# A change to a kernel

A Trainium2 kernel in raw Bass. Each change is traced through the code before it is run; then its result is given, and at the end why.

## The inputs

The reference program's inputs, by name, type and shape:

~~~text
L0_attn_hidden_states: float32 [4, 1024, 256]
L0_attn_Wq: float32 [256, 256]
L0_attn_bq: float32 [256]
L0_attn_Wk: float32 [256, 256]
L0_attn_bk: float32 [256]
L0_attn_Wv: float32 [256, 256]
L0_attn_bv: float32 [256]
L0_attn_Wo: float32 [256, 256]
L0_attn_bo: float32 [256]
L0_attn_emb_rel_k: float32 [1, 9, 16]
L0_attn_emb_rel_v: float32 [1, 9, 16]
L0_ffn_gate_w: float32 [256, 8]
L0_ffn_gate_b: float32 [8]
L0_ffn_w1: float32 [8, 256, 1024]
L0_ffn_w3: float32 [8, 256, 1024]
L0_ffn_w2: float32 [8, 1024, 256]
~~~

## The kernel

This version passes the check below. Parts that the changes do not touch are left out, as marked.

~~~python
import concourse.bass as bass
from concourse import mybir
from contextlib import ExitStack
F32 = mybir.dt.float32
BF16 = mybir.dt.bfloat16
F16 = mybir.dt.float16
ALU = mybir.AluOpType
ACT = mybir.ActivationFunctionType
AX = mybir.AxisListType
P = 128
NB, L, E = 4, 1024, 256
H, D = 16, 16
T = NB * L
NT = T // P
TB = L // P
KC = E // P
CH = 512
NC = T // CH
CT = CH // P
W = 4
NM = 2 * W + 1
# ... lines 22 to 29 stand in the diff
FC = F // P
TS = 2 * P
XE = E + 4
NS = 2 * T // TS + X - 1
N_ZERO = NS * TS // P // 6
FAR = -1e30
# ... lines 36 to 43 stand in the diff
def scratch(nc):
    def dram(name, shape, dt):
        return nc.dram_tensor(name, shape, dt, kind="Internal").ap()
    return dict(
        xn=dram("xn_rows", [T, E], F32),
        q=dram("q_rows", [T, E], F32),
# ... lines 50 to 61 stand in the diff
        def ps(name, shape, dt=F32):
            return ctx.enter_context(nc.psum_tensor("a_" + name, shape, dt))
        def sem(name):
            return ctx.enter_context(nc.semaphore("a_" + name))
# ... lines 66 to 70 left out
        relk = sb("relk", [P, NM])
# ... lines 72 to 77 left out
        std = sb("std", [P, CT])
        rstd = sb("rstd", [P, CT])
# ... lines 80 to 88 stand in the diff
        krow = sb("krow", [P, CT, E])
        pT = ps("pT", [P, 2, CH])
        pqk = ps("pqk", [P, 2 * KC, CH])
        pv = ps("pv", [P, 2, CH])
        w_in, const_ok, x_in = sem("w_in"), sem("const_ok"), sem("x_in")
# ... lines 94 to 107 stand in the diff
            body(0, 0, 0)
            body(1, 1, 0)
# ... lines 110 to 114 left out
        with nc.Block() as block:
            @block.sync
            def _(sp):
                sp.dma_start(xt[:], x_v[0]).then_inc(x_in, 16)
                for n, src in (("q", Wq), ("k", Wk), ("v", Wv)):
                    sp.dma_start(w[n][:], src.rearrange("(k p) e -> p k e", p=P)).then_inc(w_in, 16)
# ... lines 121 to 126 stand in the diff
                                 allow_slow_non_contiguous=True).then_inc(w_in, 16)
                sp.dma_start(gw[:], gate_w.rearrange("(k p) e -> p k e", p=P)).then_inc(w_in, 16)
                sp.dma_start(gb[:], gate_b.rearrange("(o e) -> o e", o=1).broadcast_to([P, X])).then_inc(w_in, 16)
                sp.wait_ge(const_ok, 1)
                for a in (dr["k"], dr["v"]):
                    for r in (0, W + T):
                        sp.dma_start(a[r:r + W, :], zpad[:]).then_inc(st_pad, 16)
                def put_xn(n):
                    sp.wait_ge(xn_ok, n + 1)
                    sp.dma_start(rows_view(dr["xn"])[n], xn[:]).then_inc(st_xn, 16)
                    if not isinstance(n, int) or n + 1 < NC:
# ... lines 138 to 150 stand in the diff
                    sp.wait_ge(v_out, n + 1)
                    sp.dma_start(rows_view(dr["v"], W)[n], vrow[:]).then_inc(st_v, 16)
                    sp.dma_start(rows_view(dr["vx"])[n], vx[:].rearrange("p i h v -> p i (h v)")).then_inc(st_v, 16)
                    sp.wait_ge(krow_ok, n + 1)
# ... lines 155 to 161 stand in the diff
                put_xn(0)
                chunks(sp, chunk)
                sp.wait_ge(st_pad, 64)
# ... lines 165 to 174 stand in the diff
                nc.gpsimd.memset(vx[:, :, :, D:D + 1], 1.0).then_inc(const_ok, 1)
                nc.gpsimd.memset(hmask[:], 1.0).then_inc(const_ok, 1)
                pool.wait_ge(const_ok, 4)
                nc.gpsimd.affine_select(out=hmask[:], in_=hmask[:], compare_op=ALU.is_ge, fill=0.0, base=0,
                                        pattern=[[-D, 8]], channel_multiplier=1).then_inc(const_ok, 1)
                pool.wait_ge(const_ok, 5)
                nc.gpsimd.affine_select(out=hmask[:], in_=hmask[:], compare_op=ALU.is_ge, fill=0.0, base=D - 1,
                                        pattern=[[D, 8]], channel_multiplier=-1).then_inc(const_ok, 1)
                pool.wait_ge(const_ok, 6)
                pool.wait_ge(w_in, 16 * N_LOAD)
                nc.gpsimd.tensor_tensor(rk[:], relk[:].rearrange("p (m o) -> p m o", o=1).broadcast_to([P, NM, 8]),
                                        hmask[:].rearrange("p (o h) -> p o h", o=1).broadcast_to([P, NM, 8]),
                                        ALU.mult).then_inc(const_ok, 1)
            @block.vector
            def _(dve):
                def normed(n):
                    STEPS = 4
                    def link(ins, k):
                        ins.then_inc(dchain, 1)
                        dve.wait_ge(dchain, n * STEPS + k)
# ... lines 195 to 226 left out
                def relative(n):
                    dve.wait_ge(rel_ok, n + 1)
                    for i in range(CT):
                        o = (i % 2) * RG
                        nc.vector.tensor_tensor(logits[:, n * CT + i, :], pv[:, i // 2, o + RELW:o + RG], gb[:], ALU.add)
                        src = pv[:, i // 2, o:o + RELW].rearrange("p (c m h) -> p c m h", c=2, m=NM)
                        for k in range(KC):
                            last = nc.vector.tensor_tensor(
                                band[:, n * CT + i, :, k * 8:(k + 1) * 8], src[:, k, :, :],
                                c["edge"][:, n * CT + i, :].rearrange("p (m o) -> p m o", o=1).broadcast_to([P, NM, 8]),
                                ALU.add)
                    last.then_inc(rel_out, 1)
                def chunk(n, u, b):
                    if not isinstance(n, int) or n + 1 < NC:
# ... lines 241 to 253 stand in the diff
            @block.scalar
            def _(act):
                def root(n):
                    act.wait_ge(var_ok, n + 1)
                    nc.scalar.activation(std[:], std[:], ACT.Sqrt).then_inc(std_ok, 1)
                def keep_normed(n, u):
                    act.wait_ge(tp_ok, n + 1)
                    for k in range(KC):
                        last = nc.scalar.copy(xnT[:, u, k, :], pT[:, k, :])
                    last.then_inc(xnT_ok, 1)
                def chunk(n, u, b):
                    more = not isinstance(n, int) or n + 1 < NC
# ... lines 266 to 272 stand in the diff
                                                    scale=float(D) ** -0.5 if a < KC else 1.0)
# ... lines 274 to 280 stand in the diff
                    after(act, st_rows, 32 * n)
                    for i in range(2):
                        last = nc.scalar.copy(qrow[:, 2 * i:2 * i + 2, :],
                                              pqk[:, i, :].rearrange("p (i e) -> p i e", i=2))
                    last.then_inc(qrow_ok, 1)
                    for i in range(2):
# ... lines 287 to 301 stand in the diff
                def columns(n):
                    pe.wait_ge(xn_ok, n + 1)
                    after(pe, xnT_ok, n)
                    for k in range(KC):
                        for i in range(CT):
                            last = nc.tensor.transpose(pT[:, k, i * P:(i + 1) * P], xn[:, i, k * P:(k + 1) * P], c["ident"][:])
                    last.then_inc(tp_ok, 1)
                def chunk(n, u, b):
                    pe.wait_ge(xnT_ok, n + 1)
                    for a in range(2 * KC):
                        m = a % KC
                        if m == 0:
                            after(pe, (qrow_ok, krow_ok)[a // KC], n)
                        for k in range(KC):
                            last = nc.tensor.matmul(pqk[:, a, :], w["qk"[a // KC]][:, k, m * P:(m + 1) * P], xnT[:, u, k, :],
# ... lines 317 to 322 stand in the diff
                                                    w["v"][:, k, :], start=(k == 0), stop=(k == KC - 1))
# ... lines 324 to 334 left out
                    pe.wait_ge(v_out, n + 1)
                    for i in range(CT):
# ... lines 337 to 341 left out
                        for k in range(KC):
                            last = nc.tensor.matmul(pv[:, i // 2, o:o + X], xnT[:, u, k, i * P:(i + 1) * P], gw[:, k, :],
                                                    start=(k == 0), stop=(k == KC - 1))
# ... lines 345 to 354 stand in the diff
    MLEAD = 9
    QUOTA = 52
    X1 = TB * HG
    B1, B2, BP = 2, 3, 4
    with ExitStack() as ctx:
        def sb(name, shape, dt=F32):
            return ctx.enter_context(nc.sbuf_tensor("t_" + name, shape, dt))
        def ps(name, shape, dt=F32):
            return ctx.enter_context(nc.psum_tensor("t_" + name, shape, dt))
        def sem(name):
# ... lines 365 to 381 stand in the diff
        qw = sb("qw", [P, 2, E])
        kw = sb("kw", [P, 2, NM * E])
        dot = sb("dot", [P, 2, NM * H])
        xn_in, sent, zero_ok, zero_out = sems("xn_in"), sems("sent"), sem("zero_ok"), sem("zero_out")
        sums_out, meta_ok = sem("sums_out"), sem("meta_ok")
        win_early, win_in = sems("win_early"), sems("win_in")
        mul_ok, sum_ok, band_ok, bmax_ok = sem("mul_ok"), sem("sum_ok"), sem("band_ok"), sem("bmax_ok")
        fold_ok, part_ok = sem("fold_ok"), sem("part_ok")
        s1 = ps("s1", [P, B1, L])
        s2 = ps("s2", [P, B2, CH])
        po = ps("po", [P, CH])
        in1, in2, vin, ones_ok = sems("in1_"), sems("in2_"), sems("vin"), sem("ones_ok")
        zeros_ok, wsum_ok, wsum_in = sem("zeros_ok"), sem("wsum_ok"), sems("wsum_in")
        s1_ok, mx_ok, chain, mparts_ok, mt_ps_ok, mt_ok, m_in = (
# ... lines 396 to 403 stand in the diff
        def freed(g, u, n):
            return g * XS + n - 2 + (1 if u == 0 and n < 2 else 0)
        def value_turn(k):
# ... lines 407 to 414 stand in the diff
        q_v = dr["q"].rearrange("(n p) e -> n p e", p=P)
        k_v = dr["k"][0:T, :].rearrange("(n p) e -> n p e", p=P)
        with nc.Block() as block:
# ... lines 418 to 433 stand in the diff
                load_window(sp, 0, 0, win_early)
# ... lines 435 to 437 left out
                for t in range(2, TB + 2):
                    sp.wait_ge(part_ok, PIECES * (t - 1))
# ... lines 440 to 442 left out
                def step(g, b2, g2, u, more1=True, more2=True):
                    maximum(g + 1, 1 - u)
                    if more1:
                        sp.wait_ge(s1_ok, X1 * (g + 2))
# ... lines 447 to 457 left out
                for z in range(N_ZERO // 2, N_ZERO):
                    sp.dma_start(zeros[z], zero[:].broadcast_to([P, 6, XE])).then_inc(zero_out, 16)
# ... lines 460 to 463 left out
                sp.dma_start(sums, zero[:, :, 0:E].broadcast_to([P, NT + 1, E])).then_inc(sums_out, 16)
                step(10, 3, 0, 0)
                step(11, 3, 1, 1)
                step(12, 3, 2, 0)
                step(13, 3, 3, 1, more1=False)
                step(14, 0, 0, 0, more1=False, more2=False)
                sp.wait_ge(sums_out, 16)
# ... lines 471 to 477 stand in the diff
                nc.gpsimd.tensor_copy(zero[:, 0, E:E + 1], spare[:]).then_inc(zero_ok, 1)
                xn_v = dr["xn"].rearrange("(c i p) e -> c p i e", p=P, i=CT)
                def products(t, u, k):
# ... lines 481 to 485 left out
                    nc.gpsimd.tensor_tensor(held, held, qw[:, u:u + 1, :].broadcast_to([P, NM, E]), ALU.mult).then_inc(mul_ok, 1)
# ... lines 487 to 523 left out
                for t in range(TB):
                    if t < TB - 1:
                        products(t + 1, (t + 1) % 2, (t + 1) // 2)
                    pool.wait_ge(part_ok, PIECES * (t + 1))
                    add_to_band(t, t % 2)
                for t in range(TB, NT):
                    pool.wait_ge(mparts_ok, (t - TB) // 2 + 1)
# ... lines 531 to 538 left out
                    pool.wait_ge(sent[u], 16 * NT)
# ... lines 540 to 563 stand in the diff
                    pe.wait_ge(exp_ok, g * XS + HG * (k + 1))
                    if i == 0:
                        after(pe, oa_ok, 2 * g + half)
                    for h in range(HG):
                        last = nc.tensor.matmul(po[h * VW:(h + 1) * VW, :], vx[:, u, i, h * VW:(h + 1) * VW],
                                                pr[:, k % BP, h, :], start=(i == 0), stop=(i == TB - 1),
                                                tile_position=(0, h * VW))
                    last.then_inc(pv_ok, 1)
                def output_rows(g, half):
                    pe.wait_ge(ot_ok, 2 * g + half + 1)
                    for i in range(CT):
                        last = nc.tensor.transpose(po[:, i * P:(i + 1) * P], ot[:, i * P:(i + 1) * P], c["ident"][:])
# ... lines 576 to 593 stand in the diff
                            values(g - 1, 1 - u, 2 * TB - 1)
                        if n == 7 and carried:
                            output_rows(g - 1, 1)
                        if n == TB * HG + 7:
# ... lines 598 to 600 left out
                                values(g, u, k)
# ... lines 602 to 609 stand in the diff
                with pe.Fori(0, NG // 2 - 1) as r:
                    group(2 * r + 1, 1, r + 1)
                    group(2 * r + 2, 0, r + 2)
                group(NG - 1, 1, NG // 2, more=False)
# ... lines 614 to 616 left out
            def _(dve):
                CHAIN = 3
                bmax_v = bmax[:].rearrange("p (b i) (g h) -> p b g h i", i=TB, h=HG)
# ... lines 620 to 633 left out
                def maxima(b, v):
                    def link(ins, k):
                        ins.then_inc(chain, 1)
                        dve.wait_ge(chain, g * CHAIN + k)
                    g, u = NG // NB * b + v, v % 2
                    g0 = g == 0
                    for n in range(X1):
                        h, i, buf = n // TB, n % TB, n % B1
# ... lines 642 to 647 left out
                        dve.wait_ge(s1_ok, g * X1 + n + 1)
                        nc.vector.tensor_tensor_reduce(
                            out=seen[:, buf, :], in0=s1[:, buf, :], in1=c["hide"][:, (TB - 1 - i) * P:(TB - 1 - i) * P + L],
                            scale=1.0, scalar=LOW, op0=ALU.add, op1=ALU.max, accum_out=mx[:, h, i:i + 1]).then_inc(mx_ok, 1)
                    if g0:
                        band_maximum(TB - 2)
# ... lines 654 to 662 stand in the diff
                dve.wait_ge(zeros_ok, 1)
                for b in range(NB):
# ... lines 665 to 670 stand in the diff
            def _(act):
                def copy_sums(g, half):
                    act.wait_ge(pv_ok, 2 * TB * g + TB * (half + 1))
                    nc.scalar.copy(ot[:], po[:]).then_inc(ot_ok, 1)
                oa_v = oa[:].rearrange("p (b s i) (g h) v -> p b s g i h v", i=CT, s=2, h=HG)
                def keep_rows(b, v, half):
                    act.wait_ge(otT_ok, 2 * (NG // NB * b + v) + half + 1)
                    nc.scalar.copy(oa_v[:, b, half, v],
                                   po[:].rearrange("p (i h v) -> p i h v", h=HG, v=VW)[:, :, :, 0:D + 1]).then_inc(oa_ok, 1)
# ... lines 680 to 686 stand in the diff
                def sum_weights(i):
                    act.wait_ge(wsum_in[i % 2], 16 * (i // 2 + 1))
                    w = kw[:, i % 2, 0:KC * F]
                    nc.scalar.activation(w, w, ACT.Abs, accum_out=wsum[:, i:i + 1]).then_inc(wsum_ok, 1)
# ... lines 691 to 693 left out
                def exps(b, v, before=None):
                    g, u = NG // NB * b + v, v % 2
                    for n in range(XS):
                        k = n // HG
# ... lines 698 to 704 stand in the diff
                            keep_rows(*before, 1)
                        if n == TB * HG + 3:
# ... lines 707 to 733 left out
    def sb(name, shape, dt=F32):
        return ctx.enter_context(nc.sbuf_tensor("r_" + name, shape, dt))
    def sem(name):
        return ctx.enter_context(nc.semaphore("r_" + name))
# ... lines 738 to 746 left out
    first = sb("first", [P, 2, NT])
    hot = sb("hot", [P, 2, NT, X])
    rest = sb("rest", [P, NT, X])
# ... lines 750 to 774 left out
        count = [0]
        def then(ins):
            count[0] += 1
            ins.then_inc(made, 1)
            pool.wait_ge(made, count[0])
# ... lines 780 to 782 left out
        then(nc.gpsimd.affine_select(out=tri[:], in_=tri[:], compare_op=ALU.is_gt, fill=0.0, base=0,
                                     pattern=[[1, P]], channel_multiplier=-1))
# ... lines 785 to 791 left out
        count = [0]
        def then(ins):
            count[0] += 1
            ins.then_inc(chain, 1)
            dve.wait_ge(chain, count[0])
# ... lines 797 to 799 left out
        for k, src in ((0, logits), (1, rest)):
# ... lines 801 to 821 left out
        a, step = 0, 1
# ... lines 823 to 830 left out
        b, step = 0, 1
# ... lines 832 to 861 left out
        def sb(name, shape, dt=F32):
            return ctx.enter_context(nc.sbuf_tensor("e_" + name, shape, dt))
        def ps(name, shape, dt=F32):
            return ctx.enter_context(nc.psum_tensor("e_" + name, shape, dt))
        def sem(name):
            return ctx.enter_context(nc.semaphore("e_" + name))
# ... lines 868 to 879 left out
        bound = sb("bound", [P, 2, X])
# ... lines 881 to 900 left out
        py = ps("py", [P, ST, CH])
        w_in, x_in, y_out = sems("w_in"), sems("x_in"), sems("y_out")
# ... lines 903 to 905 left out
        ws_in, wh_ok, wl_ok, xl_ok, setup, ones_ok, wt_ok, wb_ok = (
            sems("ws_in"), sem("wh_ok"), sem("wl_ok"), sem("xl_ok"), sem("setup"), sem("ones_ok"), sem("wt_ok"), sem("wb_ok"))
# ... lines 908 to 931 left out
        on = sb("on", [P, 2, E])
# ... lines 933 to 1050 left out
                            last = nc.tensor.transpose(px[:, j, i * P:(i + 1) * P], xr[:, u, i, j * P:(j + 1) * P], c["ident"][:])
# ... lines 1052 to 1073 left out
                    nc.tensor.transpose(pcol[:, 0, 0:P], e[:, j, 0:P], c["ident"][:])
                    nc.tensor.transpose(pcol[0:R1, 0, P:2 * P], e[:, j, P:P + R1], c["ident"][:]).then_inc(et_ps_ok, 1)
# ... lines 1076 to 1088 left out
                        last = nc.tensor.transpose(pcol[:, 1, k * P:(k + 1) * P], on[:, j, k * P:(k + 1) * P], c["ident"][:])
# ... lines 1090 to 1118 left out
                nc.tensor.transpose(px[0:2 * X, 0, 0:P], wsum[:], c["ident"][:]).then_inc(wt_ok, 1)
# ... lines 1120 to 1184 left out
                def link(ins):
                    ins.then_inc(chain, 1)
# ... lines 1187 to 1253 left out
                def then(ins):
                    steps[0] += 1
                    ins.then_inc(setup, 1)
                    dve.wait_ge(setup, steps[0])
                dve.wait_ge(wt_ok, 1)
                then(nc.vector.tensor_reduce(wmax[:], px[0:2 * X, 0, 0:P], AX.X, ALU.max))
                then(nc.vector.tensor_scalar(diag[:], c["ident"][0:2 * X, 0:2 * X], wmax[:, 0:1], None, ALU.mult))
# ... lines 1261 to 1288 left out
        def sb(name, shape, dt=F32):
            return ctx.enter_context(nc.sbuf_tensor("c_" + name, shape, dt))
        def sem(name):
            return ctx.enter_context(nc.semaphore("c_" + name))
# ... lines 1293 to 1313 left out
def constants(nc, c):
    with ExitStack() as ctx:
        made = ctx.enter_context(nc.semaphore("const_made"))
        with nc.Block() as block:
            @block.gpsimd
            def _(pool):
                count = [0]
                def then(ins):
                    count[0] += 1
                    ins.then_inc(made, 1)
                    pool.wait_ge(made, count[0])
                for m in (c["ident"], c["ident16"]):
# ... lines 1326 to 1339 stand in the diff
                then(nc.gpsimd.affine_select(out=first, in_=first, compare_op=ALU.is_ge, fill=FAR, base=-W,
                                             pattern=[[0, NB], [1, NM]], channel_multiplier=1))
                then(nc.gpsimd.affine_select(out=final, in_=final, compare_op=ALU.is_ge, fill=FAR, base=P - 1 + W,
                                             pattern=[[0, NB], [-1, NM]], channel_multiplier=-1))
def build(nc, x, Wq, bq, Wk, bk, Wv, bv, Wo, bo, rel_k, rel_v, gate_w, gate_b, w1, w3, w2, out, stages=9):
# ... lines 1345 to 1376 stand in the diff
_INS = ['L0_attn_hidden_states', 'L0_attn_Wq', 'L0_attn_bq', 'L0_attn_Wk', 'L0_attn_bk', 'L0_attn_Wv', 'L0_attn_bv',
        'L0_attn_Wo', 'L0_attn_bo', 'L0_attn_emb_rel_k', 'L0_attn_emb_rel_v', 'L0_ffn_gate_w', 'L0_ffn_gate_b',
        'L0_ffn_w1', 'L0_ffn_w3', 'L0_ffn_w2']
def kernel(**inputs):
# ... lines 1381 to 1385 left out
    for name in _INS:
        a = _np.ascontiguousarray(inputs[name])
        arrays[f"in_{name}_dram"] = a
        args.append(nc.dram_tensor(f"in_{name}_dram", a.shape, mybir.dt.from_np(a.dtype), kind="ExternalInput").ap())
    args.append(nc.dram_tensor("out_0_dram", (NB, L, E), F32, kind="ExternalOutput").ap())
# ... lines 1391 to 1393 left out
~~~

## The check

Each version is built for the chip and then run in the instruction-level simulator with its race detector on. The run must end, and the outputs must be finite and agree with the reference within bounds. A version can fail by a data race, a semaphore race, a deadlock, NaN or inf, wrong values, a read of memory that it has not written, or a refusal by the build. The simulator fills memory that was never written with NaN and refuses most reads of bytes that still belong to an earlier tile.

## Change 1, to the kernel above

~~~diff
--- before.py
+++ after.py
@@ -22,8 +22,14 @@
 HG = 4
 NG = NB * H // HG
 VW = 32
-ROWS = 6 * D
+PARTS = 2
+Q_PARTS = (0, 0, 1)
+K_PARTS = (1, 0, 0)
+ROWS = len(Q_PARTS) * D
 MROWS = 2
+SIDE = P // 2
+STACK = SIDE + MROWS
+UNIT, ONE = 2.0 ** 10, 2.0 ** 12
 BW = P + 2 * W
 X = 8
 F = 1024
@@ -36,8 +42,6 @@
 LOW = -3e38
 HIDE = L + (TB - 1) * P
 EPS = 1e-5
-Q_PLACES = ((0, 3, 1), (3, 6, 2), (4, 5, 1))
-K_PLACES = ((2, 5, 1), (1, 6, 4), (0, 1, 1))
 def after(eng, sem, value):
     if not (isinstance(value, int) and value <= 0):
         eng.wait_ge(sem, value)
@@ -50,12 +54,12 @@
         k=dram("k_rows", [W + T + W, E], F32),
         v=dram("v_rows", [W + T + W, E], F32),
         vx=dram("vx_rows", [T, H * VW], F32),
-        sq=dram("q_stack", [NB, H // HG, HG, ROWS, L], BF16),
-        sk=dram("k_stack", [NB, H // HG, HG, ROWS, L], BF16),
+        sq=dram("q_parts", [PARTS, NB, H // HG, HG, D, L], F16),
+        sk=dram("k_parts", [PARTS, NB, H // HG, HG, D, L], F16),
         xs=dram("slot_rows", [NS * TS, XE], F32),
         moe=dram("expert_sums", [T + P, E], F32),
     )
-def norm_and_project(nc, c, dr, x, Wq, bq, Wk, bk, Wv, bv, rel_k, gate_w, gate_b, band, dst, meta, spare, table, iota_e, slot_expert):
+def norm_and_project(nc, c, dr, x, Wq, bq, Wk, bk, Wv, bv, rel_k, gate_w, gate_b, band, dst, meta, spare, table, iota_e, slot_expert, size):
     with ExitStack() as ctx:
         def sb(name, shape, dt=F32):
             return ctx.enter_context(nc.sbuf_tensor("a_" + name, shape, dt))
@@ -80,9 +84,14 @@
         xn = sb("xn", [P, CT, E])
         xnT = sb("xnT", [P, 2, KC, CH])
         qkT = sb("qkT", [P, 2 * KC, CH])
-        rest = sb("rest", [P, 2 * KC, CH])
+        brow = sb("brow", [P, 2, E])
+        wsq = sb("wsq", [P, 2, KC, E])
+        rsq = sb("rsq", [P, NM])
+        full = sb("full", [P, P])
+        bound = sb("bound", [P, 2, E])
+        most = sb("most", [P, 4])
         logits = sb("logits", [P, NT, X])
-        part = [sb(f"part{i}", [P, 2 * KC, CH], BF16) for i in range(3)]
+        part = [sb(f"part{i}", [P, 2 * KC, CH], F16) for i in range(PARTS)]
         vrow = sb("vrow", [P, CT, E])
         vx = sb("vx", [P, CT, H, VW])
         qrow = sb("qrow", [P, CT, E])
@@ -94,14 +103,17 @@
         dchain, var_ok, std_ok, xn_ok = sem("dchain"), sem("var_ok"), sem("std_ok"), sem("xn_ok")
         tp_ok, xnT_ok, qk_ok, v_ok, qkT_ok = sem("tp_ok"), sem("xnT_ok"), sem("qk_ok"), sem("v_ok"), sem("qkT_ok")
         rows_ok, rel_ok, qrow_ok, krow_ok = sem("rows_ok"), sem("rel_ok"), sem("qrow_ok"), sem("krow_ok")
-        v_out, rel_out, rest_ok, bias_ok = sem("v_out"), sem("rel_out"), sem("rest_ok"), sem("bias_ok")
-        part_ok = [sem(f"part_ok{i}") for i in range(3)]
+        v_out, rel_out, bias_ok = sem("v_out"), sem("rel_out"), sem("bias_ok")
+        full_ok, square_ok, norm_ok, most_ok, root_ok, size_ok = (
+            sem("full_ok"), sem("square_ok"), sem("norm_ok"), sem("most_ok"), sem("root_ok"), sem("size_ok"))
+        part_ok = [sem(f"part_ok{i}") for i in range(PARTS)]
         st_xn, st_rows, st_v, st_pad = sem("st_xn"), sem("st_rows"), sem("st_v"), sem("st_pad")
-        st_part = [sem(f"st_part{i}") for i in range(3)]
+        st_part = [sem(f"st_part{i}") for i in range(PARTS)]
         x_v = x.rearrange("(n i p) e -> n p i e", p=P, i=CT)
         def rows_view(a, off=0):
             return a[off:off + T, :].rearrange("(n i p) e -> n p i e", p=P, i=CT)
-        N_LOAD = 3 + 2 + 1 + 8 + 2
+        N_LOAD = 3 + 2 + 2 + 1 + 8 + 2
+        SIZES = 7
         RELW = NM * H
         RG = RELW + X
         def chunks(eng, body):
@@ -121,6 +133,7 @@
                 for i, src in enumerate((bq, bk)):
                     sp.dma_start(bcol[:, i, :], src.rearrange("(k p) -> p k", p=P),
                                  allow_slow_non_contiguous=True).then_inc(w_in, 16)
+                    sp.dma_start(brow[:, i, :], src.rearrange("(o e) -> o e", o=1).broadcast_to([P, E])).then_inc(w_in, 16)
                 sp.dma_start(bvb[:], bv.rearrange("(o e) -> o e", o=1).broadcast_to([P, E])).then_inc(w_in, 16)
                 for h in range(8):
                     sp.dma_start(relk[h * D:(h + 1) * D, :], rel_k[0].rearrange("m d -> d m"),
@@ -138,13 +151,10 @@
                         sp.dma_start(xt[:], x_v[n + 1]).then_inc(x_in, 16)
                 def put_part(n, b, u, p):
                     sp.wait_ge(part_ok[p], n + 1)
-                    for a, (stack, (j0, j1, step)) in enumerate(((dr["sq"], Q_PLACES[p]), (dr["sk"], K_PLACES[p]))):
-                        count = len(range(j0, j1, step))
+                    for a, parts in enumerate((dr["sq"], dr["sk"])):
                         for k in range(KC):
-                            rows = stack[b, 2 * k:2 * k + 2, :, :, u * CH:(u + 1) * CH].rearrange(
-                                "g h (d j) c -> (g h d) j c", j=6)
-                            src = part[p][:, a * KC + k, :].rearrange("p (o c) -> p o c", o=1)
-                            sp.dma_start(rows[:, j0:j1:step, :], src.broadcast_to([P, count, CH])).then_inc(st_part[p], 16)
+                            rows = parts[p, b, 2 * k:2 * k + 2, :, :, u * CH:(u + 1) * CH].rearrange("g h d c -> (g h d) c")
+                            sp.dma_start(rows, part[p][:, a * KC + k, :]).then_inc(st_part[p], 16)
                 def chunk(n, u, b):
                     put_xn_next(n)
                     put_part(n, b, u, 0)
@@ -155,7 +165,6 @@
                     sp.dma_start(rows_view(dr["q"])[n], qrow[:]).then_inc(st_rows, 16)
                     sp.dma_start(rows_view(dr["k"], W)[n], krow[:]).then_inc(st_rows, 16)
                     put_part(n, b, u, 1)
-                    put_part(n, b, u, 2)
                 def put_xn_next(n):
                     if not isinstance(n, int) or n + 1 < NC:
                         put_xn(n + 1)
@@ -165,10 +174,11 @@
                 sp.wait_ge(st_xn, 16 * NC)
                 sp.wait_ge(st_v, 32 * NC)
                 sp.wait_ge(st_rows, 32 * NC)
-                for p in range(3):
+                for p in range(PARTS):
                     sp.wait_ge(st_part[p], 16 * 2 * KC * NC)
             @block.gpsimd
             def _(pool):
+                nc.gpsimd.memset(full[:], 1.0).then_inc(full_ok, 1)
                 nc.gpsimd.memset(zpad[:], 0.0).then_inc(const_ok, 1)
                 nc.gpsimd.memset(vx[:], 0.0).then_inc(const_ok, 1)
                 pool.wait_ge(const_ok, 2)
@@ -241,13 +251,38 @@
                         normed(n + 1)
                     values(n)
                     dve.wait_ge(part_ok[0], n + 1)
-                    after(dve, part_ok[2], n)
-                    nc.vector.tensor_tensor(rest[:], qkT[:], part[0][:], ALU.subtract).then_inc(rest_ok, 1)
+                    after(dve, st_part[1], 16 * 2 * KC * n)
+                    for a in range(2):
+                        rows = slice(a * KC, (a + 1) * KC)
+                        last = nc.vector.scalar_tensor_tensor(out=part[1][:, rows, :], in0=qkT[:, rows, :], scalar=size[:, a:a + 1],
+                                                              in1=part[0][:, rows, :], op0=ALU.mult, op1=ALU.subtract)
+                    last.then_inc(part_ok[1], 1)
                     relative(n)
-                    dve.wait_ge(part_ok[1], n + 1)
-                    after(dve, st_part[2], 16 * 2 * KC * n)
-                    nc.vector.tensor_tensor(part[2][:], rest[:], part[1][:], ALU.subtract).then_inc(part_ok[2], 1)
+                def sizes():
+                    steps = [0]
+                    def then(ins):
+                        steps[0] += 1
+                        ins.then_inc(size_ok, 1)
+                        dve.wait_ge(size_ok, steps[0])
+                    dve.wait_ge(square_ok, 2)
+                    dve.wait_ge(norm_ok, 1)
+                    then(nc.vector.scalar_tensor_tensor(out=bound[:], in0=pv[:, 0, :].rearrange("p (a e) -> p a e", a=2),
+                                                        scalar=float(E), in1=bound[:], op0=ALU.mult, op1=ALU.add))
+                    nc.vector.tensor_reduce(most[:, 2:3], pv[:, 1, 0:NM], AX.X, ALU.max)
+                    then(nc.vector.tensor_reduce(most[:, 0:2], bound[:], AX.X, ALU.max))
+                    nc.vector.tensor_scalar(most[:, 0:1], most[:, 0:1], 2.0 / D, 1e-6, ALU.mult, ALU.max)
+                    then(nc.vector.scalar_tensor_tensor(out=most[:, 3:4], in0=most[:, 1:2], scalar=2.0, in1=most[:, 2:3],
+                                                        op0=ALU.mult, op1=ALU.add))
+                    nc.vector.tensor_scalar(most[:, 1:2], most[:, 3:4], 2.0, 1e-6, ALU.mult, ALU.max).then_inc(most_ok, 1)
+                    dve.wait_ge(root_ok, 1)
+                    then(nc.vector.reciprocal(most[:, 2:4], most[:, 0:2]))
+                    nc.vector.tensor_scalar(size[:, 0:2], most[:, 2:4], UNIT, None, ALU.mult)
+                    then(nc.vector.tensor_tensor(size[:, 3:4], most[:, 0:1], most[:, 1:2], ALU.mult))
+                    nc.vector.tensor_tensor(size[:, 2:3], size[:, 0:1], size[:, 1:2], ALU.mult)
+                    then(nc.vector.tensor_scalar(size[:, 3:4], size[:, 3:4], UNIT ** -2, None, ALU.mult))
+                    nc.vector.tensor_scalar(size[:, 4:5], size[:, 3:4], ONE, None, ALU.mult).then_inc(size_ok, 1)
                 normed(0)
+                sizes()
                 dve.wait_ge(w_in, 16 * N_LOAD)
                 dve.wait_ge(const_ok, 3)
                 chunks(dve, chunk)
@@ -266,7 +301,7 @@
                     if more:
                         root(n + 1)
                     act.wait_ge(qk_ok, n + 1)
-                    after(act, rest_ok, n)
+                    after(act, part_ok[1], n)
                     for a in range(2 * KC):
                         last = nc.scalar.activation(qkT[:, a, :], pqk[:, a, :], ACT.Identity,
                                                     bias=bcol[:, a // KC, a % KC:a % KC + 1],
@@ -274,7 +309,11 @@
                     last.then_inc(qkT_ok, 1)
                     act.wait_ge(qkT_ok, n + 1)
                     after(act, st_part[0], 16 * 2 * KC * n)
-                    nc.scalar.copy(part[0][:], qkT[:]).then_inc(part_ok[0], 1)
+                    act.wait_ge(size_ok, SIZES)
+                    for a in range(2):
+                        rows = slice(a * KC, (a + 1) * KC)
+                        last = nc.scalar.activation(part[0][:, rows, :], qkT[:, rows, :], ACT.Copy, scale=size[:, a:a + 1])
+                    last.then_inc(part_ok[0], 1)
                     if more:
                         keep_normed(n + 1, 1 - u)
                     act.wait_ge(rows_ok, n + 1)
@@ -287,15 +326,17 @@
                         last = nc.scalar.copy(krow[:, 2 * i:2 * i + 2, :],
                                               pqk[:, 2 + i, :].rearrange("p (i e) -> p i e", i=2))
                     last.then_inc(krow_ok, 1)
-                    act.wait_ge(rest_ok, n + 1)
-                    after(act, part_ok[2], n)
-                    after(act, st_part[1], 16 * 2 * KC * n)
-                    nc.scalar.copy(part[1][:], rest[:]).then_inc(part_ok[1], 1)
                 root(0)
                 act.wait_ge(w_in, 16 * N_LOAD)
+                for a in range(2):
+                    nc.scalar.activation(wsq[:, a], w["qk"[a]][:], ACT.Square)
+                nc.scalar.activation(rsq[:], relk[:], ACT.Square).then_inc(square_ok, 1)
+                nc.scalar.activation(bound[:], brow[:], ACT.Square).then_inc(square_ok, 1)
                 nc.scalar.mul(bcol[:, 0, :], bcol[:, 0, :], float(D) ** -0.5).then_inc(bias_ok, 1)
+                keep_normed(0, 0)
                 act.wait_ge(bias_ok, 1)
-                keep_normed(0, 0)
+                act.wait_ge(most_ok, 1)
+                nc.scalar.activation(most[:, 0:2], most[:, 0:2], ACT.Sqrt).then_inc(root_ok, 1)
                 chunks(act, chunk)
             @block.tensor
             def _(pe):
@@ -317,6 +358,7 @@
                                                     start=(k == 0), stop=(k == KC - 1))
                     last.then_inc(qk_ok, 1)
                     after(pe, rel_out, n)
+                    pe.wait_ge(size_ok, SIZES)
                     for i in range(CT):
                         for k in range(KC):
                             last = nc.tensor.matmul(pv[:, i // 2, (i % 2) * E:(i % 2 + 1) * E], xnT[:, u, k, i * P:(i + 1) * P],
@@ -345,10 +387,16 @@
                     last.then_inc(rel_ok, 1)
                 columns(0)
                 pe.wait_ge(w_in, 16 * N_LOAD)
+                pe.wait_ge(full_ok, 1)
+                pe.wait_ge(square_ok, 1)
+                for a in range(2):
+                    for k in range(KC):
+                        nc.tensor.matmul(pv[:, 0, a * E:(a + 1) * E], full[:], wsq[:, a, k, :], start=(k == 0), stop=(k == KC - 1))
+                nc.tensor.matmul(pv[:, 1, 0:NM], full[:], rsq[:], start=True, stop=True).then_inc(norm_ok, 1)
                 pe.wait_ge(const_ok, 7)
                 chunks(pe, chunk)
             route(nc, block, ctx, logits, rel_out, pT, dst, meta, spare, table, iota_e, slot_expert)
-def attention(nc, c, dr, band, bmax, neg, oa, dst, meta, spare, w1, w3, wsum):
+def attention(nc, c, dr, band, bmax, neg, oa, dst, meta, spare, w1, w3, wsum, size):
     XS = 2 * TB * HG
     PIECES, FOLDS = 3, 4
     HF = XS // X
@@ -365,17 +413,16 @@
             return ctx.enter_context(nc.semaphore("t_" + name))
         def sems(name):
             return [sem(f"{name}{i}") for i in range(2)]
-        q1 = sb("q1", [P, 2, HG, L], BF16)
-        k1 = sb("k1", [P, 2, HG, L], BF16)
-        q2 = sb("q2", [P, 2, HG, L], BF16)
-        k2 = sb("k2", [P, 2, HG, L], BF16)
+        qs = sb("qs", [P, 2, HG, L], F16)
+        ks = sb("ks", [P, 2, HG, L], F16)
+        lows, highs = slice(0, ROWS), slice(SIDE, STACK + ROWS)
         vx = sb("vx", [P, 2, TB, HG * VW])
         pr = sb("pr", [P, BP, HG, CH])
         mx = sb("mx", [P, HG, TB])
         seen = sb("seen", [P, 2, L], BF16)
         mb = sb("mb", [P, HG, TB])
-        mparts = sb("mparts", [P, 4, HG, TB], BF16)
-        mt = sb("mt", [2 * HG * TB, P], BF16)
+        mparts = sb("mparts", [P, 4, HG, TB], F16)
+        mt = sb("mt", [2 * HG * TB, P], F16)
         ot = sb("ot", [P, CH])
         zero = sb("zero", [P, 1, XE])
         xn = sb("xn", [P, 2, CT, XE])
@@ -396,8 +443,9 @@
             sem("s1_ok"), sem("mx_ok"), sem("chain"), sem("mparts_ok"), sem("mt_ps_ok"), sem("mt_ok"), sem("m_in"))
         s2_ok, exp_ok, pv_ok, ot_ok, otT_ok, oa_ok = (
             sem("s2_ok"), sem("exp_ok"), sem("pv_ok"), sem("ot_ok"), sem("otT_ok"), sem("oa_ok"))
-        sq = dr["sq"].rearrange("b g h r c -> (b g) r h c")
-        sk = dr["sk"].rearrange("b g h r c -> (b g) r h c")
+        sq = dr["sq"].rearrange("s b g h d c -> (b g) s d h c")
+        sk = dr["sk"].rearrange("s b g h d c -> (b g) s d h c")
+        N_STACK = 2 * ROWS // D
         vd = dr["vx"].rearrange("(b i p) (g v) -> b g p i v", p=P, i=TB, v=HG * VW)
         def turn(u, n):
             return (u * XS + n) % B2
@@ -407,8 +455,13 @@
             half, i = k // TB, k % TB
             return half * TB * HG + max((12, 13, 14)[i] if i < 3 else 0, HG * (i + 1) + 2)
         def far_pieces(tile, half):
-            a, b = max(tile * P - W, half * CH), min(tile * P + P + W, half * CH + CH)
-            return [(a - half * CH, b - a, a - (tile * P - W))] if a < b else []
+            pieces = []
+            for r in range(2):
+                first = tile * P + r * SIDE - W
+                a, b = max(first, half * CH), min(first + SIDE + 2 * W, half * CH + CH)
+                if a < b:
+                    pieces.append((r, a - half * CH, b - a, a - (tile * P - W)))
+            return pieces
         def load_window(eng, t, u, came):
             eng.dma_start(qw[:, u, :], q_v[t]).then_inc(came[u], 16)
             eng.dma_start(kw[:, u, :], bass.AP(k_v[t].tensor, k_v[t].offset, [[E, P], [1, NM * E]])).then_inc(came[u], 16)
@@ -418,16 +471,18 @@
             @block.sync
             def _(sp):
                 def load1(g, u):
-                    for dst, src in ((q1, sq), (k1, sk)):
-                        sp.dma_start(dst[0:ROWS, u], src[g]).then_inc(in1[u], 16)
+                    for dst, src, parts in ((qs, sq, Q_PARTS), (ks, sk, K_PARTS)):
+                        for j, part in enumerate(parts):
+                            sp.dma_start(dst[j * D:(j + 1) * D, u], src[g, part]).then_inc(in1[u], 16)
                 def load2(g, b, gg, u):
-                    for dst, src in ((q2, sq), (k2, sk)):
-                        sp.dma_start(dst[0:ROWS, u], src[g]).then_inc(in2[u], 16)
+                    for dst, src, parts in ((qs, sq, Q_PARTS), (ks, sk, K_PARTS)):
+                        for j, part in enumerate(parts):
+                            sp.dma_start(dst[STACK + j * D:STACK + (j + 1) * D, u], src[g, part]).then_inc(in2[u], 16)
                     sp.dma_start(vx[:, u], vd[b, gg]).then_inc(vin[u], 16)
                 def maximum(g, u):
                     sp.wait_ge(mt_ok, g + 1)
                     for j in range(MROWS):
-                        sp.dma_start(q2[ROWS + j:ROWS + j + 1, u].rearrange("o h (i t) -> o (h i) t", t=P),
+                        sp.dma_start(qs[SIDE + j:SIDE + j + 1, u].rearrange("o h (i t) -> o (h i) t", t=P),
                                      mt[j * HG * TB:(j + 1) * HG * TB, :]).then_inc(m_in, 16)
                 zeros = dr["xs"].rearrange("(z r p) e -> z p r e", p=P, r=6)
                 load1(0, 0)
@@ -471,7 +526,7 @@
             @block.gpsimd
             def _(pool):
                 for u in range(2):
-                    nc.gpsimd.memset(k2[ROWS:ROWS + MROWS, u], 1.0).then_inc(ones_ok, 1)
+                    nc.gpsimd.memset(ks[SIDE:STACK, u], ONE).then_inc(ones_ok, 1)
                 pool.wait_ge(ones_ok, 2)
                 nc.gpsimd.memset(zero[:], 0.0).then_inc(zero_ok, 1)
                 pool.wait_ge(zero_ok, 1)
@@ -540,24 +595,26 @@
             @block.tensor
             def _(pe):
                 def pass1(g, u, n):
+                    n, half = n // 2, n % 2
                     h, i, buf = n // TB, n % TB, n % B1
-                    if n == 0:
-                        after(pe, mt_ok, g)
-                    after(pe, mx_ok, g * X1 + n - B1 + 1)
-                    for half in range(2):
-                        last = nc.tensor.matmul(s1[:, buf, half * CH:(half + 1) * CH], q1[0:ROWS, u, h, i * P:(i + 1) * P],
-                                                k1[0:ROWS, u, h, half * CH:(half + 1) * CH], start=True, stop=True)
-                    last.then_inc(s1_ok, 1)
+                    if half == 0:
+                        if n == 0:
+                            after(pe, mt_ok, g)
+                        after(pe, mx_ok, g * X1 + n - B1 + 1)
+                    last = nc.tensor.matmul(s1[:, buf, half * CH:(half + 1) * CH], qs[lows, u, h, i * P:(i + 1) * P],
+                                            ks[lows, u, h, half * CH:(half + 1) * CH], start=True, stop=True, tile_position=(0, 0))
+                    if half == 1:
+                        last.then_inc(s1_ok, 1)
                 def pass2(g, u, n):
                     half, i, h, bank = n // (TB * HG), n // HG % TB, n % HG, turn(u, n)
                     after(pe, exp_ok, freed(g, u, n))
                     far = far_pieces(i, half)
-                    last = nc.tensor.matmul(s2[:, bank, :], k2[0:ROWS + MROWS, u, h, i * P:(i + 1) * P],
-                                            q2[0:ROWS + MROWS, u, h, half * CH:(half + 1) * CH],
-                                            start=True, stop=not far)
-                    for a, m, j in far:
-                        last = nc.tensor.matmul(s2[:, bank, a:a + m], c["ident16"][:], c["far"][:, j:j + m],
-                                                start=False, stop=True)
+                    last = nc.tensor.matmul(s2[:, bank, :], ks[highs, u, h, i * P:(i + 1) * P],
+                                            qs[highs, u, h, half * CH:(half + 1) * CH],
+                                            start=True, stop=not far, tile_position=(SIDE, 0))
+                    for x, (r, a, m, j) in enumerate(far):
+                        last = nc.tensor.matmul(s2[:, bank, a:a + m], c["eye"][SIDE:P, r, :], c["far"][SIDE:P, r, j:j + m],
+                                                start=False, stop=(x == len(far) - 1), tile_position=(SIDE, 0))
                     last.then_inc(s2_ok, 1)
                 def values(g, u, k):
                     half, i = k // TB, k % TB
@@ -576,18 +633,18 @@
                     last.then_inc(otT_ok, 1)
                 def maximum_rows(g):
                     pe.wait_ge(mparts_ok, g + 1)
-                    nc.tensor.transpose(s1[:, 0, 0:P // 2].bitcast(BF16), mparts[:].rearrange("p j h i -> p (j h i)"),
+                    nc.tensor.transpose(s1[:, 0, 0:P // 2].bitcast(F16), mparts[:].rearrange("p j h i -> p (j h i)"),
                                         c["ident16"][:]).then_inc(mt_ps_ok, 1)
                 def group(g, u, k, more=True, carried=True):
-                    pe.wait_ge(in2[u], 32 * k)
+                    pe.wait_ge(in2[u], 16 * N_STACK * k)
                     pe.wait_ge(vin[u], 16 * k)
                     pe.wait_ge(m_in, 16 * MROWS * (g + 1))
                     if more:
-                        pe.wait_ge(in1[1 - u], 32 * (k + u))
+                        pe.wait_ge(in1[1 - u], 16 * N_STACK * (k + u))
                     done = 0
                     for n in range(XS):
                         pass2(g, u, n)
-                        while more and done < min(X1, -(-X1 * (n + 1) // QUOTA)):
+                        while more and done < min(XS, -(-XS * (n + 1) // QUOTA)):
                             pass1(g + 1, 1 - u, done)
                             done += 1
                         if n == 2 and carried:
@@ -602,8 +659,8 @@
                         if n == XS - MLEAD and more:
                             maximum_rows(g + 1)
                 pe.wait_ge(ones_ok, 2)
-                pe.wait_ge(in1[0], 32)
-                for n in range(X1):
+                pe.wait_ge(in1[0], 16 * N_STACK)
+                for n in range(XS):
                     pass1(0, 0, n)
                 maximum_rows(0)
                 group(0, 0, 1, carried=False)
@@ -654,9 +711,10 @@
                         band_maximum(TB - 1)
                     dve.wait_ge(mx_ok, (g + 1) * X1)
                     dve.wait_ge(bmax_ok, TB * (b + 1))
-                    link(nc.vector.tensor_tensor(mb[:], mx[:], bmax_v[:, b, v], ALU.max), 1)
-                    link(nc.vector.tensor_scalar(mparts[:, 0], mb[:], -1.0, None, ALU.mult), 2)
-                    link(nc.vector.scalar_tensor_tensor(out=mparts[:, 1], in0=mb[:], scalar=-1.0, in1=mparts[:, 0],
+                    link(nc.vector.scalar_tensor_tensor(out=mb[:], in0=bmax_v[:, b, v], scalar=size[:, 2:3], in1=mx[:],
+                                                        op0=ALU.mult, op1=ALU.max), 1)
+                    link(nc.vector.tensor_scalar(mparts[:, 0], mb[:], -1.0 / ONE, None, ALU.mult), 2)
+                    link(nc.vector.scalar_tensor_tensor(out=mparts[:, 1], in0=mb[:], scalar=-1.0 / ONE, in1=mparts[:, 0],
                                                         op0=ALU.mult, op1=ALU.subtract), 3)
                     nc.vector.tensor_tensor(neg_v[:, b, v], mparts[:, 0], mparts[:, 1], ALU.add).then_inc(mparts_ok, 1)
                 nc.vector.memset(mparts[:], 0.0).then_inc(zeros_ok, 1)
@@ -665,6 +723,8 @@
                     for v in range(NG // NB):
                         maxima(b, v)
                 dve.wait_ge(mparts_ok, NG)
+                nc.vector.tensor_scalar(neg[:], neg[:], size[:, 4:5], None, ALU.mult).then_inc(mparts_ok, 1)
+                dve.wait_ge(mparts_ok, NG + 1)
                 nc.vector.tensor_tensor(band[:], band[:], neg[:].rearrange("p n (o h) -> p n o h", o=1).broadcast_to(
                     [P, NT, NM, H]), ALU.add)
             @block.scalar
@@ -680,7 +740,7 @@
                 def keep_maximum(g):
                     act.wait_ge(mt_ps_ok, g + 1)
                     after(act, m_in, 16 * MROWS * g)
-                    nc.scalar.copy(mt[:], s1[0:2 * HG * TB, 0, 0:P // 2].bitcast(BF16)).then_inc(mt_ok, 1)
+                    nc.scalar.copy(mt[:], s1[0:2 * HG * TB, 0, 0:P // 2].bitcast(F16)).then_inc(mt_ok, 1)
                 wsrc = [a[e].rearrange("(k p) f -> p k f", p=P) for a in (w1, w3) for e in range(X)]
                 def load_weights(i):
                     act.dma_start(kw[:, i % 2, 0:KC * F].rearrange("p (k f) -> p k f", k=KC), wsrc[i]).then_inc(wsum_in[i % 2], 16)
@@ -698,7 +758,8 @@
                         act.wait_ge(s2_ok, g * XS + n + 1)
                         if n % HG == 0:
                             after(act, pv_ok, g * 2 * TB + k - BP + 1)
-                        nc.scalar.activation(pr[:, k % BP, n % HG], s2[:, turn(u, n)], ACT.Exp).then_inc(exp_ok, 1)
+                        nc.scalar.activation(pr[:, k % BP, n % HG], s2[:, turn(u, n)], ACT.Exp,
+                                             scale=size[:, 3:4]).then_inc(exp_ok, 1)
                         if n == 3 and before:
                             copy_sums(g - 1, 1)
                         if n == 8 and before:
@@ -1326,14 +1387,19 @@
                     then(nc.gpsimd.memset(m[:], 0.0))
                     then(nc.gpsimd.affine_select(out=m[:], in_=m[:], compare_op=ALU.not_equal, fill=1.0, base=0,
                                                  pattern=[[-1, P]], channel_multiplier=1))
+                then(nc.gpsimd.memset(c["eye"][:], 0.0))
                 then(nc.gpsimd.memset(c["far"][:], FAR))
-                then(nc.gpsimd.affine_select(out=c["far"][:], in_=c["far"][:], compare_op=ALU.is_ge, fill=0.0, base=0,
-                                             pattern=[[1, BW]], channel_multiplier=-1))
-                then(nc.gpsimd.affine_select(out=c["far"][:], in_=c["far"][:], compare_op=ALU.is_ge, fill=0.0, base=2 * W,
-                                             pattern=[[-1, BW]], channel_multiplier=1))
+                for r in range(2):
+                    eye, far, low = c["eye"][:, r, :], c["far"][:, r, :], (1 - r) * SIDE
+                    then(nc.gpsimd.affine_select(out=eye, in_=eye, compare_op=ALU.not_equal, fill=1.0, base=-low,
+                                                 pattern=[[-1, P]], channel_multiplier=1))
+                    then(nc.gpsimd.affine_select(out=far, in_=far, compare_op=ALU.is_ge, fill=0.0, base=low,
+                                                 pattern=[[1, BW]], channel_multiplier=-1))
+                    then(nc.gpsimd.affine_select(out=far, in_=far, compare_op=ALU.is_ge, fill=0.0, base=2 * W - low,
+                                                 pattern=[[-1, BW]], channel_multiplier=1))
                 middle = c["hide"][:, (TB - 1) * P - W:TB * P + W]
                 then(nc.gpsimd.memset(c["hide"][:], 0.0))
-                then(nc.gpsimd.tensor_copy(middle, c["far"][:]))
+                then(nc.gpsimd.tensor_copy(middle, c["far"][:, 1, :]))
                 then(nc.gpsimd.memset(c["edge"][:], 0.0))
                 first = c["edge"][:].rearrange("p (b i) m -> p b i m", i=TB)[:, :, 0, :]
                 final = c["edge"][:].rearrange("p (b i) m -> p b i m", i=TB)[:, :, TB - 1, :]
@@ -1345,32 +1411,33 @@
     with ExitStack() as ctx:
         def sb(name, shape, dt=F32):
             return ctx.enter_context(nc.sbuf_tensor(name, shape, dt))
-        c = dict(ident=sb("ident", [P, P]), ident16=sb("ident16", [P, P], BF16), far=sb("far", [P, BW], BF16),
-                 hide=sb("hide", [P, HIDE], BF16),
-                 edge=sb("edge", [P, NT, NM]))
+        c = dict(ident=sb("ident", [P, P]), edge=sb("edge", [P, NT, NM]))
         nc.disable_value_cache = True
         x = x.rearrange("b l e -> (b l) e")
         out = out.rearrange("b l e -> (b l) e")
         dr = scratch(nc)
         band = sb("band", [P, NT, NM, H])
-        neg = sb("neg", [P, NT, H])
         oa = sb("oa", [P, NT, H, D + 1])
         dst = sb("dst", [P, NT, 2], mybir.dt.int32)
         meta = sb("meta", [P, NT, 4])
         spare = sb("spare", [P, 1])
+        size = sb("size", [P, 5])
         table = sb("table", [1, NS], mybir.dt.int32)
         slot_expert = sb("slot_expert", [P, NS])
         iota_e = sb("iota_e", [P, X])
         wsum = sb("wsum", [P, 2 * X])
-        constants(nc, c)
         with ExitStack() as early:
             def sb_early(name, shape, dt=F32):
                 return early.enter_context(nc.sbuf_tensor(name, shape, dt))
             bmax = sb_early("bmax", [P, NT, H])
-            norm_and_project(nc, c, dr, x, Wq, bq, Wk, bk, Wv, bv, rel_k, gate_w, gate_b, band, dst, meta, spare, table, iota_e, slot_expert)
+            neg = sb_early("neg", [P, NT, H])
+            c.update(ident16=sb_early("ident16", [P, P], F16), eye=sb_early("eye", [P, 2, P], BF16),
+                     far=sb_early("far", [P, 2, BW], BF16), hide=sb_early("hide", [P, HIDE], BF16))
+            constants(nc, c)
+            norm_and_project(nc, c, dr, x, Wq, bq, Wk, bk, Wv, bv, rel_k, gate_w, gate_b, band, dst, meta, spare, table, iota_e, slot_expert, size)
             if stages < 2: return
             if stages == 2: return
-            attention(nc, c, dr, band, bmax, neg, oa, dst, meta, spare, w1, w3, wsum)
+            attention(nc, c, dr, band, bmax, neg, oa, dst, meta, spare, w1, w3, wsum, size)
             if stages < 4: return
         finish_and_experts(nc, c, dr, x, Wo, bo, rel_v, band, oa, w1, w3, w2, table, iota_e, slot_expert, wsum)
         combine(nc, dr, oa[:].rearrange("p n h v -> p n (h v)")[:, :, 0:E], out)
~~~

### Trace

1. Hunks in order.
 - Constants: `ROWS` = 3*16 = 48, `SIDE` 64, `STACK` 66, `UNIT` 2^10, `ONE` 2^12.
 - Scratch `sq`, `sk` become fp16 parts.
 - First phase: buffers `brow`, `wsq`, `rsq`, `full`, `bound`, `most`; two fp16 `part`s instead of three bf16 plus `rest`; semaphores `full_ok` to `size_ok`; two `brow` loads; `put_part`; `sizes()` on Vector; Scalar and Tensor start-up.
 - Attention: `q1,q2` merge into `qs` and `k1,k2` into `ks`; new `far_pieces`, loads, memset, `pass1`/`pass2` with tile positions, scaled maximum, scaled exp.
 - Constants `eye` and `far` are per half; `neg`, `ident16`, `far`, `hide` move to `early`.

2. Is the load count right? The loads are 3 weights, 2 `bcol`, 2 `brow`, `bvb`, 8 `relk`, `gw` and `gb`: 18. `N_LOAD = 3 + 2 + 2 + 1 + 8 + 2` is 18. It agrees.

3. Does `size_ok` reach `SIZES = 7`? The `then` calls are `bound`, reduce of `most[:, 0:2]`, `most[:, 3:4]`, reciprocal, `size[:, 3:4]` product, its scaling: 6. The last `size[:, 4:5]` adds one: 7. The `steps` waits run 1 to 6 in the same order.

4. Do same-engine reads in `sizes()` see finished data? The Trainium skill's Vector page says the drain alone does not make a read-after-write safe, so each pair counts. `most[:, 2:3]` is reduced without an increment, but the later `then` is waited for on the in-order queue before it is read. `most[:, 3:4]` is waited for before `most[:, 1:2]` is written from it. `size[:, 0:2]` is followed by a waited `then` before `size[:, 2:3]` reads it. `size[:, 3:4]` is waited for before its scaling and again before `size[:, 4:5]`. `most[:, 0:2]` goes to Scalar through `most_ok` and returns through `root_ok`. Closed.

5. Does the start-up deadlock? Vector: `normed(0)` needs `root(0)`, the first Scalar work. Scalar then squares (`square_ok` 1, 2), scales the bias, and `keep_normed(0, 0)` waits `tp_ok`, which Tensor's `columns(0)` gives after `xn_ok`. Tensor waits `w_in`, `full_ok`, `square_ok` 1 and increments `norm_ok`. Vector needs `square_ok` 2 and `norm_ok`, then gives `most_ok`; Scalar gives `root_ok`. Chain is acyclic. `square_ok` 1 comes from `rsq`, issued after both `wsq` writes on a FIFO engine.

6. Are the `pv` groups and bank reuse sound? Group a=0 finishes its k=0,1 before a=1 starts; the start clears bits of the bank, not the finished data. `rsq` goes to bank 1. The next `pv` writer in `chunk` has `pe.wait_ge(size_ok, SIZES)`, after both Vector reads. The `bound` instruction has one PSUM input, the legal number.

7. Chunk buffers with `rest_ok` removed. Chunk 0: Scalar writes `qkT`, then `part[0]` after `size_ok` 7; Vector waits `part_ok[0]` 1 and writes `part[1]`. Chunk 1: `after(act, part_ok[1], 1)` covers Vector's reads of `qkT` and `part[0]`; `st_part[0]` 64 covers the stores. Vector's rewrite of `part[1]` waits `st_part[1]` 64, and each `put_part` makes 2*KC = 4 DMAs. The last chunk, n=7, waits 448. The closing wait is 512. `part_ok[2]` appears nowhere now.

8. Could fp16 overflow? A normalised row has squared norm at most E, and (a+b)^2 <= 2(a^2+b^2), giving `2.0 / D` for q including its scale. For k plus rel the same is applied twice, with `rsq` an overestimate. So scaled entries stay under 2^10, dots under 16*2^20 = 2^24, and `mb / ONE` under 2^12. The residual keeps about 22 bits. Both fit.

9. Do the scales agree? Products are logits times `size[:, 2:3]`; `size[:, 3:4]` is its inverse. `bmax` is multiplied by `size[:, 2:3]`; the memset `ONE` restores the maximum rows; `neg` gets `size[:, 4:5]`, inverse times `ONE`. Exp uses `scale=size[:, 3:4]`. FAR stays hugely negative, exp 0. Consistent.

10. Stack rows. `load1` fills 0..47, `load2` 66..113, memset 64..65 of `ks`, `maximum` 64..65 of `qs`. `highs` is 64..113, all written; `lows` 0..47. `N_STACK` = 96//16 = 6, and each load makes 3+3 DMAs: 96 per slot, as the waits ask. `src[g, part]` is [16, HG, L], equal to the destination. The SP lines in `step` that gate reloads are partly left out and unchanged; `s1_ok` still rises once per row tile, X1 = 32 per group.

11. Pass1 split. XS = 64; `done` runs 0..63, n//2 gives 0..31 with halves 0, 1. By n=51 of a group, ceil(64*52/52) = 64 are issued, before `maximum_rows` at n=55. The `mx_ok` and `mt_ok` waits sit at half 0, before any write of the buffer. Half 1 increments `s1_ok`, and matmuls complete in program order.

12. Do two row tiles meet in one bank? The Trainium skill's PSUM page makes that an error. `s1` (4 banks) takes (0,0); `s2` (3 banks) takes only (64,0), the far matmuls included; `po` is the eighth. The transpose into `s1` follows Vector's maxima through `mparts_ok`, and `mt_ok` guards the next pass1. No bank mixes two in flight.

13. Far pieces. `eye` r=0: one where p - 64 = column, so partitions 64..127 give columns 0..63; r=1 gives 64..127. `far` r=0 keeps p-64 <= j <= p-56, r=1 p <= j <= p+8. Tile 0, half 0: first = -4, piece (0,0,68,4); r=1: first 60, piece (1,60,72,64). Tile 3: r=1 first 444, b 512: m=68; half 1 takes a=512, m=4, j=132, in the 136 wide `far`. `stop` falls on the last piece. `hide` copies `far[:, 1]`, the old band.

14. Lifetimes and types. `constants` now runs inside `early`, after all its tensors exist. `neg` is used up in attention. Whether a left-out line of the last phases uses `ident16` or `far` cannot be seen. The transpose is fp16 in, out and identity. The first phase sheds `rest` (8 KiB) and one part (4 KiB) against about 9 KiB new, and attention sheds two stacks.

15. `neg` is scaled after `mparts_ok` NG and read after NG+1; Pool's greatest wait is 12. The riskiest new access is `part[0]`/`qkT` reuse without `rest`, closed by `after(act, part_ok[1], n)`; next the `pv` reuse, closed by `size_ok`. No fault was found, so a pass is forecast, with the remaining doubt in left-out lines.

Verdict before the run: it passes the check (chance of passing: 82 in 100).

### Result

The version passed the check. It also gave the right result on a Trainium2 chip.

## Why change 1 passed

A near version failed with a semaphore race:

~~~text
SemaphoreRace: PE (I-1718) waits for semaphore $120 a_square_ok >= 3, which can be met by Pool (I-493) (incremented it to 1), Activation (I-1499) (incremented it to 3) and also by Activation (I-1499) (incremented it to 3), Activation (I-1500) (incremented it to 4): on hardware the wait may pass after either.
~~~

From that version to this one (the hunks that bear on the fault; one other is left out):

~~~diff
--- before.py
+++ after.py
@@ -105,6 +105,6 @@
         rows_ok, rel_ok, qrow_ok, krow_ok = sem("rows_ok"), sem("rel_ok"), sem("qrow_ok"), sem("krow_ok")
         v_out, rel_out, bias_ok = sem("v_out"), sem("rel_out"), sem("bias_ok")
-        square_ok, norm_ok, most_ok, root_ok, size_ok = (
-            sem("square_ok"), sem("norm_ok"), sem("most_ok"), sem("root_ok"), sem("size_ok"))
+        full_ok, square_ok, norm_ok, most_ok, root_ok, size_ok = (
+            sem("full_ok"), sem("square_ok"), sem("norm_ok"), sem("most_ok"), sem("root_ok"), sem("size_ok"))
         part_ok = [sem(f"part_ok{i}") for i in range(PARTS)]
         st_xn, st_rows, st_v, st_pad = sem("st_xn"), sem("st_rows"), sem("st_v"), sem("st_pad")
@@ -179,5 +179,5 @@
             @block.gpsimd
             def _(pool):
-                nc.gpsimd.memset(full[:], 1.0).then_inc(square_ok, 1)
+                nc.gpsimd.memset(full[:], 1.0).then_inc(full_ok, 1)
                 nc.gpsimd.memset(zpad[:], 0.0).then_inc(const_ok, 1)
                 nc.gpsimd.memset(vx[:], 0.0).then_inc(const_ok, 1)
@@ -265,5 +265,5 @@
                         ins.then_inc(size_ok, 1)
                         dve.wait_ge(size_ok, steps[0])
-                    dve.wait_ge(square_ok, 4)
+                    dve.wait_ge(square_ok, 2)
                     dve.wait_ge(norm_ok, 1)
                     then(nc.vector.scalar_tensor_tensor(out=bound[:], in0=pv[:, 0, :].rearrange("p (a e) -> p a e", a=2),
@@ -331,5 +331,5 @@
                 for a in range(2):
                     nc.scalar.activation(wsq[:, a], w["qk"[a]][:], ACT.Square)
-                nc.scalar.activation(rsq[:], relk[:], ACT.Square).then_inc(square_ok, 2)
+                nc.scalar.activation(rsq[:], relk[:], ACT.Square).then_inc(square_ok, 1)
                 nc.scalar.activation(bound[:], brow[:], ACT.Square).then_inc(square_ok, 1)
                 nc.scalar.mul(bcol[:, 0, :], bcol[:, 0, :], float(D) ** -0.5).then_inc(bias_ok, 1)
@@ -388,5 +388,6 @@
                 columns(0)
                 pe.wait_ge(w_in, 16 * N_LOAD)
-                pe.wait_ge(square_ok, 3)
+                pe.wait_ge(full_ok, 1)
+                pe.wait_ge(square_ok, 1)
                 for a in range(2):
                     for k in range(KC):
~~~

The three inputs to Tensor's first `pv` matmuls come from two engines: Pool writes `full`, while Scalar writes `wsq` and `rsq`.

In the near version Pool's memset added 1 to `square_ok`, Scalar's `rsq` added 2, and its `bound` square added 1. Tensor waited for 3. The message names both ways to get there: Pool's 1 with I-1499's 2, or I-1499's 2 with I-1500's 1. The second way passes without the memset of `full` having finished, so the ones operand was unprotected. The rule is that an increment which the wait did not count, and which can take the place of a counted one in reaching the value, must be ordered after the wait or after the increments that it counted; I-1500's is ordered after neither the wait nor Pool's increment.

This version gives the memset its own `full_ok`, and Tensor has `pe.wait_ge(full_ok, 1)` and `pe.wait_ge(square_ok, 1)`. Only Scalar now raises `square_ok`: first by `rsq`, issued after both `wsq` squares, then by `bound`. The Trainium skill says Scalar's queue is strict FIFO, so 1 means `rsq` and 2 means `bound`, the value Vector waits for before it reads `bound`.

The near version on a chip is not run. This version gave the right result there.

The trace in hindsight. The forecast was right. Step 5 decided it: it lists `full_ok` and `square_ok` 1 as separate waits and notes that `square_ok` 1 comes from `rsq` after both `wsq` writes. It did not ask what would follow if Pool and Scalar shared one semaphore, and step 15 named other accesses as riskiest.



Steps 10 and 14 rested partly on left-out lines: part of the SP gates in `step`, and possible later uses of `ident16` or `far`. The pass and the chip result show that neither fails here.

To carry over. When a start-up wait covers writes from two engines, list every subset of increments that can reach its value in an order the code allows. If one subset omits a needed writer, as 2 + 1 did for `full`, the wait does not protect that write.
